# A change to a kernel

A Trainium2 kernel in raw Bass for eight cores. Each change is traced through the code before it is run; then its result is given, and at the end why.

## The inputs

From the reference program:

~~~python
kernel_name = 'mk_prb_d1_jaxref_1024_5ca4b2'
~~~

The reference program's inputs, by name, type and shape, before any split over the cores:

~~~text
L0_attn_x: float32 [4, 4096, 1024]
L0_attn_w_qkv: float32 [3072, 1024]
L0_attn_b_qkv: float32 [3072]
L0_attn_w_g1: float32 [64, 1024]
L0_attn_b_g1: float32 [64]
L0_attn_w_g2: float32 [1024, 64]
L0_attn_b_g2: float32 [1024]
L0_attn_w_out: float32 [1024, 1024]
L0_attn_b_out: float32 [1024]
L0_attn_ln_g: float32 [1024]
L0_attn_ln_b: float32 [1024]
L0_ffn_Wfc_s: float32 [1024, 4096]
L0_ffn_bfc_s: float32 [4096]
L0_ffn_Wproj_s: float32 [4096, 1024]
L0_ffn_bproj_s: float32 [1024]
L0_ffn_Wr: float32 [1024, 8]
L0_ffn_Wfc: float32 [8, 1024, 4096]
L0_ffn_bfc: float32 [8, 4096]
L0_ffn_Wproj: float32 [8, 4096, 1024]
L0_ffn_bproj: float32 [8, 1024]
~~~

## The kernel

This version passes the check below. Parts that the changes do not touch are left out, as marked.

~~~python
import numpy as np
import ml_dtypes
import concourse.bass as bass
import concourse.mybir as mybir
from concourse.bass_utils import run_bass_kernel_spmd
F32 = mybir.dt.float32
BF16 = mybir.dt.bfloat16
I32 = mybir.dt.int32
U32 = mybir.dt.uint32
AF = mybir.ActivationFunctionType
ALU = mybir.AluOpType
AX = mybir.AxisListType
B, SEQ, H = 4, 4096, 1024
T = 2048
NT = 16
NE = 8
EPS = 1e-5
CAP = 576
COL = CAP // 2
MAXPASS = 32
CF_BFC = 82
S_BANKS = (6, 7, 0, 1, 2, 3, 4, 5)
QUAD = 32
PJ_A = (4, 5, 6, 7, 0)
PJ_B = (1, 2, 3, 4, 5)
def build_nc():
    nc = bass.Bass("TRN2", target_bir_lowering=False)
    def din(name, shape, dtype=F32):
        return nc.dram_tensor(name, shape, dtype, kind="ExternalInput").ap()
# ... lines 30 to 44 left out
    d_xn = nc.dram_tensor("xn_dram", [T, H], BF16, kind="Internal").ap()
    d_list = nc.dram_tensor("list_dram", [128 * 128, 1], I32, kind="Internal").ap()
    d_tab = nc.dram_tensor("pass_dram", [MAXPASS, 2], I32, kind="Internal").ap()
    d_list2 = nc.dram_tensor("extra_list_dram", [MAXPASS, 128], I32, kind="Internal").ap()
    d_xo = nc.dram_tensor("extra_xn_dram", [MAXPASS, 128, H], BF16, kind="Internal").ap()
    d_y = nc.dram_tensor("y_dram", [NE * CAP + 1, H], F32, kind="Internal").ap()
    d_yo = nc.dram_tensor("y_extra_dram", [MAXPASS * 128 + 1, H], F32, kind="Internal").ap()
    d_out = nc.dram_tensor("out", [T, H], F32, kind="ExternalOutput").ap()
    BASE = 16512
    def A(name, shape, dtype, off):
        return nc.alloc_sbuf_tensor_at(name, shape, dtype, offset=BASE + off).ap()
    acc = [A(f"acc{i}", [128, H], F32, 4096 * i) for i in range(NT)]
    xs = [A(f"xs{i}", [128, H], F32, 4096 * i) for i in range(8)]
    ekT = [A(f"ekT{i}", [128, 8 * 512], BF16, 32768 + 8192 * i) for i in range(2)]
    vb = [A(f"vb{i}", [128, 4 * H], BF16, 49152 + 8192 * i) for i in range(2)]
    xnT = A("xnT", [128, 8 * T], BF16, 65536)
    RING = 98304
# ... lines 62 to 69 left out
    HB = 131072
# ... lines 71 to 74 left out
    RT = HB + 16384
    oneA = A("oneA", [128, 32 * 128], BF16, 0)
    oneB = A("oneB", [128, 32 * 256], BF16, 8192)
    lg_m1 = A("lg_m1", [128, 16], F32, RT)
    lg_m2 = A("lg_m2", [128, 16], F32, RT + 64)
    lg_d = A("lg_d", [128, 16], F32, RT + 128)
    lg_e = A("lg_e", [128, 16], F32, RT + 192)
    lg_den = A("lg_den", [128, 16], F32, RT + 256)
    lg_r = A("lg_r", [128, 32], F32, RT + 320)
    lg_eq = A("lg_eq", [128, 128], F32, RT + 512)
    lg_sc = A("lg_sc", [128, 128], F32, RT + 1024)
    oh1 = A("oh1", [128, 128], F32, RT + 1536)
    oh2 = A("oh2", [128, 128], F32, RT + 2048)
    lg2 = A("lg2", [128, 128], F32, RT + 2560)
    omask = A("omask", [128, 128], BF16, RT + 3072)
    tot = [A(f"tot{i}", [128, 24 * 8], F32, RT + 3584 + 768 * i) for i in range(2)]
    pos = A("pos", [128, 128], F32, RT + 5120)
    possel = A("possel", [128, 128], F32, RT + 5632)
    posk = A("posk", [128, 32], F32, RT + 6144)
    expk = A("expk", [128, 32], F32, RT + 6272)
    slf = [A(f"slf{i}", [128, 32], F32, RT + 6400 + 128 * i) for i in range(4)]
    inside = A("inside", [128, 32], F32, RT + 6912)
    sli = [A(f"sli{i}", [128, 32], I32, RT + 7040 + 128 * i) for i in range(3)]
    tb_n = A("tb_n", [128, 8], F32, RT + 7424)
    tb_g = A("tb_g", [128, 8], F32, RT + 7456)
    tb_i = A("tb_i", [128, 8], I32, RT + 7488)
    tb_f = A("tb_f", [128, 8], F32, RT + 7520)
    tb_ov = A("tb_ov", [128, 8], F32, RT + 7552)
    tb_c = [A(f"tb_c{i}", [128, 16], F32, RT + 7616 + 64 * i) for i in range(2)]
    tb_e = A("tb_e", [128, MAXPASS], F32, RT + 7744)
    tb_s = A("tb_s", [128, MAXPASS], F32, RT + 7872)
    tb_col = A("tb_col", [128, MAXPASS], F32, RT + 8000)
    tb_le = A("tb_le", [128, MAXPASS * 8], F32, RT + 8256)
    tb_lp = A("tb_lp", [128, MAXPASS * 8], F32, RT + 9280)
    s_sb = A("s_sb", [128, 512], F32, 163840)
    bvc = A("bvc", [128, 512], F32, 165888)
    xh = [A(f"xh{i}", [128, H], BF16, 163840 + 2048 * i) for i in range(2)]
    xnoT = [A(f"xnoT{i}", [128, 8 * 512], BF16, 167936 + 8192 * i) for i in range(2)]
    th = [A(f"th{i}", [128, 8 * 256], F32, 167936 + 8192 * i) for i in range(2)]
    ub = [A(f"ub{i}", [128, 128], F32, 184320 + 512 * i) for i in range(8)]
    brow_a = A("brow_a", [128, H], F32, 163840)
    brow_b = A("brow_b", [128, H], F32, 185344)
    ektm = [A(f"ektm{i}", [128, H], BF16, 184320 + 2048 * i) for i in range(4)]
    xnb = [A(f"xnb{i}", [128, H], BF16, 192512 + 2048 * i) for i in range(4)]
    xgT = A("xgT", [128, 8 * CAP], BF16, 167936)
    yst = [A(f"yst{i}", [128, 512], F32, 177152 + 2048 * i) for i in range(4)]
    bprow = A("bprow", [128, H], F32, 185344)
    xgs = [A(f"xgs{i}", [128, H], BF16, 190464 + 2048 * i) for i in range(5)]
    yg = [A(f"yg{i}", [128, H], F32, 167936 + 4096 * i) for i in range(4)]
    cursor = [200704]
    def C(name, shape, dtype, size):
        off = cursor[0]
        cursor[0] += (size + 31) // 32 * 32
        return A(name, shape, dtype, off)
    cf = C("packed_f32_sb", [128, CF_BFC + (NE + 1) * 32], F32, (CF_BFC + (NE + 1) * 32) * 4)
    bq_sb, bk_sb, bg2_sb, lng, lnb, revi = [cf[:, 8 * i:8 * i + 8] for i in range(6)]
    lane = cf[:, 48:49]
    bg1_sb = cf[0:64, 49:50]
    pit = cf[:, 50:50 + MAXPASS]
    bfc = cf[:, CF_BFC:CF_BFC + (NE + 1) * 32]
    ch = C("packed_bf16_sb", [128, 3 * 128], BF16, 768)
    ident, upper, iota = [ch[:, 128 * i:128 * i + 128] for i in range(3)]
    ones16 = C("ones16", [128, 128], BF16, 256)
    wr_sb = C("wr_sb", [128, 64], BF16, 128)
    wg1_sb = C("wg1_sb", [128, 512], BF16, 1024)
    wg2_sb = C("wg2_sb", [64, H], BF16, 2048)
    lgt = C("lgt", [128, 128], F32, 512)
    idx = C("idx", [128, 128], I32, 512)
    slots = C("slots", [128, 32], I32, 128)
    lcol = C("lcol", [128, 32], F32, 128)
    lrow = C("lrow", [128, 32], F32, 128)
    zrow = C("zrow", [8, 128], F32, 512)
    gsel = C("gsel", [128, 32], F32, 128)
    kmax = C("kmax", [128, 9 * 8], F32, 288)
    kbm = C("kbm", [128, 64], F32, 256)
    knb = C("knb", [128, 64], F32, 256)
    kz = C("kz", [128, 64], F32, 256)
    kdm = C("kdm", [128, 64], F32, 256)
    ksc = C("ksc", [128, 64], F32, 256)
    zsum = [C(f"zsum{i}", [128, 8], F32, 32) for i in range(2)]
    ztmp = C("ztmp", [128, 8], F32, 32)
    zinv = C("zinv", [128, 8], F32, 32)
    xst = [C(f"xst{i}", [128, 12], F32, 64) for i in range(4)]
    xmv = [C(f"xmv{i}", [128, 8], F32, 32) for i in range(2)]
# ... lines 159 to 175 left out
    otab = C("otab", [1, 2], I32, 32)
    oidx = C("oidx", [128, MAXPASS], I32, 4 * MAXPASS)
    obfc = C("obfc", [128, 32], F32, 128)
    assert cursor[0] <= 212864, cursor[0]
    psum = nc.alloc_psum_tensor("ps", [128, 8 * 512], F32).ap()
    def bank(b, n=512):
        return psum[:, b * 512:b * 512 + n]
    def bank16(b):
        return psum[:, b * 512:(b + 1) * 512].bitcast(BF16)
    def v3(ap, w):
        return ap.rearrange("p (c w) -> p c w", w=w)
    sem = nc.alloc_semaphore
    s_first = sem("first_constants_in")
    s_const = sem("constants_in")
    s_bv = sem("v_bias_in")
    s_half = sem("affine_rows_halved")
    s_set = sem("constants_set")
    s_x = [sem(f"x_tile{i}_in") for i in range(8)]
    s_xst = [sem(f"xn_tile{i}_stored") for i in range(4)]
    s_wr = sem("router_weights_in")
    s_wk = [sem(f"wk{i}_in") for i in range(4)]
    s_wv = [sem(f"wv{i}_in") for i in range(2)]
    s_wg = sem("gate_weights_in")
    s_wq = sem("wq_in")
    s_wo = sem("wo_in")
    s_vec = sem("vector_steps")
    s_act = sem("scalar_steps")
    s_pool = sem("gpsimd_steps")
    s_stat = sem("x_stats")
    s_rstd = sem("x_rstd")
    s_nmr = sem("x_shift")
    s_xn = sem("x_normalised")
    s_xtr = sem("xn_turned")
    s_xev = sem("xn_turned_copied")
    s_lg = sem("logits_made")
    s_lgc = sem("logits_copied")
    s_kmm = sem("k_tiles")
    s_vmm = sem("v_tiles")
    s_nb = sem("k_maxima")
    s_exp = sem("k_exponentials")
    s_vcp = sem("v_copied")
    s_ektr = sem("ek_turned")
    s_ekev = sem("ek_turned_copied")
    s_smm = sem("kv_products")
    s_sup = sem("kv_sums")
    s_dm = sem("k_max_steps")
    s_sc = sem("kv_rescales")
    s_kv = sem("kv_ready")
    s_rd = sem("router_difference")
    s_re = sem("router_exponential")
    s_mask = sem("expert_mask")
    s_pos = sem("positions_made")
    s_posc = sem("positions_taken")
    s_slot = sem("slots_ready")
    s_yz = sem("zero_row_stored")
    s_one = sem("list_selectors_made")
    s_lst = sem("lists_summed")
    s_idx = sem("lists_ready")
    s_ls = sem("lists_stored")
    s_tab = sem("pass_table")
    s_br = sem("bias_rows_in")
    s_brow = sem("bias_row_summed")
    s_badd = sem("bias_row_added")
    s_kz = sem("kv_cleared")
    s_xr = [sem(f"x_again{g}") for g in range(4)]
    s_qmm = sem("q_tiles")
    s_qact = sem("q_activated")
    s_ghm = sem("gate_hidden_made")
    s_ghc = sem("gate_hidden_copied")
    s_ao = sem("attn_tiles")
    s_y0 = sem("attn_rsqrt_guess")
    s_rs = sem("attn_rsqrt")
    s_xh = sem("attn_normalised")
    s_gmm = sem("gate_tiles")
    s_gact = sem("gate_activated")
    s_xt = sem("attn_turned")
    s_u = sem("attn_affine")
    s_gt = sem("attn_gated")
    s_om = sem("out_halves")
    s_oev = sem("out_added")
    s_xg = [sem(f"tokens{j}_in") for j in range(5)]
    s_xgtr = sem("tokens_turned")
    s_xgev = sem("tokens_turned_copied")
    s_ring = [sem(f"ring{r}_in") for r in range(4)]
# ... lines 260 to 296 left out
        def __init__(self, eng, s):
            self.eng, self.s, self.n = eng, s, 0
        def step(self, ins):
            ins.then_inc(self.s, 1)
            self.n += 1
        def settle(self):
            if self.n:
                self.eng.wait_ge(self.s, self.n)
# ... lines 305 to 311 left out
                eng.wait_ge(s_spj, 32 * c + 16 * (k - 1))
        elif k < 8:
            eng.wait_ge(s_fc, 32 * e + 4 * (k + 1))
        elif k % 4 < 3:
            eng.wait_ge(s_pjs, 6 * e + 3 * ((k - 8) // 4) + k % 4 + 1)
        else:
            eng.wait_ge(s_pj, 8 * e + 4 * ((k - 8) // 4) + 4)
    def block_source(u):
        if u < 128:
            e, k = u // 16 + 1, u % 16
            return d_wfc[e, k] if k < 8 else d_wpj[e, k - 8]
        c, k = (u - 128) // 4, (u - 128) % 4
        return d_wfc[0, 2 * c + k] if k < 2 else d_wpj[0, 4 * (k - 2) + c]
    def turn_steps(g):
        return (4, 5, 6, 7) if g == 1 else (0, 2, 4, 6) if g < 7 else ()
    def v_part(g, o):
        return (o % 4, o // 4) if g == 0 else (o // 2, o % 2)
    def k_bank(g, j):
        return 2 + j % 4 if g == 0 else 2 + j % 2
    def out_bank(i, half):
        return 7 if half == 0 else 6 if i < 10 else 5
    def nmr_count(g, t):
        return 4 * g + t + 1 if g < 2 else g + 7
    def rows(ap, r0, n):
        return ap[r0:r0 + n, :]
    def xn_target(i):
        if i < NT:
            return v3(xnT[:], T)[:, :, i * 128:(i + 1) * 128]
        return v3(xnoT[(i // 4) % 2][:], 512)[:, :, (i % 4) * 128:(i % 4) * 128 + 128]
    def xn_block(g, hc, t, n):
        if g < 4:
            c0 = hc * T + g * 512 + t * 128
            return xnT[:, c0:c0 + n]
        c0 = hc * 512 + t * 128
        return xnoT[g % 2][:, c0:c0 + n]
    def sync_program(eng):
        def load_x(i):
            eng.dma_start(xs[i % 8][:], rows(d_x, i * 128, 128)).then_inc(s_x[i % 8], 16)
        def store_xn(i):
            eng.wait_ge(s_xn, i + 1)
            eng.dma_start(rows(d_xn, i * 128, 128), xnb[i % 4][:]).then_inc(s_xst[i % 4], 16)
        for i in range(4):
            load_x(i)
        eng.dma_start(cf[:], d_cf).then_inc(s_const, 16)
        for i in range(4):
            store_xn(i)
        eng.wait_ge(s_wk[3], 16)
        for i in range(4, 8):
            load_x(i)
        for h in range(2):
            eng.dma_start(bvc[64 * h:64 * h + 64, :],
                          d_bv[h:h + 1, :].broadcast_to([64, 512])).then_inc(s_bv, 16)
        eng.wait_ge(s_wv[0], 16)
        for i in range(8, 12):
            load_x(i)
        for i in range(4, 24):
            if i < NT:
                store_xn(i)
            else:
                eng.wait_ge(s_xn, i + 1)
            load_x(i + 8)
        eng.wait_ge(s_xn, 32)
        eng.wait_ge(s_lst, 1)
        for i in range(8):
            eng.dma_start(acc[i][:], rows(d_x, i * 128, 128)).then_inc(s_xr[i // 4], 16)
        eng.wait_ge(s_smm, 64)
        for i in range(8, NT):
            eng.dma_start(acc[i][:], rows(d_x, i * 128, 128)).then_inc(s_xr[i // 4], 16)
        eng.wait_ge(s_idx, 1)
        eng.dma_start(d_list.rearrange("(p c) o -> p (c o)", c=128), idx[:]).then_inc(s_ls, 16)
        for e in range(NE):
            if e:
                eng.wait_ge(s_yev, 10 * e)
            else:
                eng.wait_ge(s_oev, 32)
            eng.dma_start(bprow[:], d_bpj[e + 1:e + 2, :].broadcast_to([128, H])
                          ).then_inc(s_bp, 16)
            for k in range(10 * e, 10 * e + 10):
                half, j = (k % 10) // 5, k % 5
                eng.wait_ge(s_yev, k + 1)
                n = 64 if j == 4 else 128
                r0 = e * CAP + j * 128
                eng.dma_start(
                    d_y[r0:r0 + n, half * 512:half * 512 + 512],
                    yst[k % 4][0:n, :]).then_inc(s_yst[k % 4], 16)
        eng.wait_ge(s_tab, 1)
        n_pass = eng.value_load(npass[0:1, 0:1])
        with eng.If(n_pass > 0):
            for b in range(4):
                eng.wait_ge(s_yst[b], 320)
            eng.wait_ge(s_pj, 64)
            eng.wait_ge(s_ls, 16)
            eng.dma_start(d_tab.rearrange("(a i) k -> a (i k)", a=1), tab[:]).then_inc(o_tab, 16)
            eng.wait_ge(o_tab, 16)
            eng.sem_inc(o_tab, -16)
            eng.wait_ge(o_zero, 1)
            eng.dma_start(d_list2, yst[0][0:MAXPASS, 0:128].bitcast(I32)).then_inc(o_yz, 16)
            eng.dma_start(d_yo[0:1, 0:512], yst[0][0:1, :]).then_inc(o_yz, 16)
            eng.dma_start(d_yo[0:1, 512:1024], yst[0][0:1, :]).then_inc(o_yz, 16)
            for n in range(2 * MAXPASS):
                eng.dma_start(
                    d_yo[1 + n // 2 * 128:129 + n // 2 * 128, n % 2 * 512:n % 2 * 512 + 512],
                    yst[0][:]).then_inc(o_yz, 16)
# ... lines 415 to 472 left out
    def gpsimd_program(eng):
# ... lines 474 to 482 left out
        def load_wk(i):
            eng.dma_start(wk_sb[:, i * 2048:(i + 1) * 2048],
                          d_wk[:, i * 2048:(i + 1) * 2048]).then_inc(s_wk[i], 16)
        def load_wv(i):
            eng.dma_start(wv_sb[:, i * 4096:(i + 1) * 4096],
                          d_wv[:, i * 4096:(i + 1) * 4096]).then_inc(s_wv[i], 16)
# ... lines 489 to 508 left out
        def fetch(u):
            if u >= 4:
                wait_block_used(eng, u - 4)
            eng.dma_start(ring[u % 4][:], block_source(u)).then_inc(s_ring[u % 4], 16)
        def gather(e, j):
            if e:
                eng.wait_ge(s_xgtr, 5 * e)
            eng.indirect_dma_start(
                out=xgs[j][:], out_offset=None, in_=d_xn,
                in_offset=bass.IndirectOffsetOnAxis(
                    idx[:, e * 16 + j:e * 16 + j + 1].bitcast(U32), 0)
            ).then_inc(s_xg[j], 16)
# ... lines 521 to 523 left out
        eng.wait_ge(s_xtr, 32)
        eng.wait_ge(s_smm, 64)
        for i in range(NT):
            r = i % 2
# ... lines 528 to 576 left out
        def gather_y(n):
            if n >= 4:
                eng.wait_ge(s_comb, n - 3)
            i, k = n // 2, n % 2
            eng.indirect_dma_start(
                out=yg[n % 4][:], out_offset=None, in_=d_y,
                in_offset=bass.IndirectOffsetOnAxis(
                    slots[:, 16 * k + i:16 * k + i + 1].bitcast(U32), 0)
            ).then_inc(s_yg[n % 4], 16)
# ... lines 586 to 603 left out
    def tensor_program(eng):
        logged = [0]
        turned = [0]
        def turn_x(i):
# ... lines 608 to 615 left out
            for hc in range(8):
                ins = eng.transpose(bank16(b)[:, hc * 128:(hc + 1) * 128],
                                    xnb[i % 4][:, hc * 128:(hc + 1) * 128], ident[:])
            ins.then_inc(s_xtr, 1)
            turned[0] = i + 1
        def logits(g, t):
            eng.wait_ge(s_xev, turned[0])
            if logged[0] == 0:
                eng.wait_ge(s_wr, 16)
            else:
                eng.wait_ge(s_lgc, logged[0])
            for hc in range(8):
                ins = eng.matmul(bank(0)[:, 0:8], xn_block(g, hc, t, 128),
                                 wr_sb[:, hc * 8:(hc + 1) * 8],
                                 start=(hc == 0), stop=(hc == 7))
            ins.then_inc(s_lg, 1)
            logged[0] += 1
        def k_tile(g, j):
            n = 8 * g + j
            if j == 0:
                eng.wait_ge(s_xev, 4 * (g + 1))
            if g == 0:
                eng.wait_ge(s_wk[j // 2], 16)
            if g:
                eng.wait_ge(s_exp, n - 1)
            elif j >= 4:
                eng.wait_ge(s_exp, j - 3)
            for hc in range(8):
                ins = eng.matmul(bank(k_bank(g, j)), wk_sb[:, j * H + hc * 128:j * H + hc * 128 + 128],
                                 xn_block(g, hc, 0, 512), start=(hc == 0), stop=(hc == 7))
            ins.then_inc(s_kmm, 1)
        def v_tile(g, o):
            n = 8 * g + o
            t, half = v_part(g, o)
            if g == 0 and o % 4 == 0:
                eng.wait_ge(s_wv[o // 4], 16)
            if n >= 2:
                eng.wait_ge(s_vcp, n - 1)
            else:
                eng.wait_ge(s_exp, 7 + o)
            for hc in range(8):
                ins = eng.matmul(bank(4 + o % 2), xn_block(g, hc, t, 128),
                                 wv_sb[:, half * 4096 + hc * 512:half * 4096 + hc * 512 + 512],
                                 start=(hc == 0), stop=(hc == 7))
            ins.then_inc(s_vmm, 1)
        def turn_ek(g, t):
            if g or t:
                eng.wait_ge(s_ekev, 4 * g + t)
            eng.wait_ge(s_exp, 8 * (g + 1))
            for c in range(8):
                ins = eng.transpose(
                    bank16(1)[:, c * 128:(c + 1) * 128],
                    ekT[g % 2][:, c * 512 + t * 128:c * 512 + t * 128 + 128], ident[:])
            ins.then_inc(s_ektr, 1)
        def kv_pair(g, c):
            if c == 0:
                eng.wait_ge(s_ekev, 4 * (g + 1))
                eng.wait_ge(s_vcp, 8 * (g + 1))
            if c % 4 == 0 and g:
                eng.wait_ge(s_sup, 2 * (g - 1) + c // 4 + 1)
            b, o = 6 + c // 4, (c % 4) * 128
            for t in range(4):
                ins = eng.matmul(bank(b)[:, o:o + 128], ektm[t][:, c * 128:(c + 1) * 128],
                                 vb[g % 2][:, t * H + c * 128:t * H + c * 128 + 128],
                                 start=(t == 0), stop=(t == 3))
            ins.then_inc(s_smm, 1)
        eng.wait_ge(s_first, 16)
        eng.wait_ge(s_set, 8)
        for t in range(4):
            turn_x(t)
        for j in range(8):
            k_tile(0, j)
            if j % 2:
                logits(0, j // 2)
        for o in range(8):
            v_tile(0, o)
            if o >= 5:
                turn_x(o - 1)
        turn_x(7)
        for g in range(1, 8):
            for j in range(8):
                if j in turn_steps(g):
                    turn_x(4 * (g + 1) + turn_steps(g).index(j))
                if g < 4 and j % 2:
                    logits(g, j // 2)
                if g == 5 and j == 1:
                    eng.wait_ge(s_mask, 1)
                    eng.wait_ge(s_xev, 25)
                    eng.matmul(bank(0)[:, 0:128], upper[:], omask[:], start=True, stop=True)
                    eng.matmul(bank(0)[:, 128:256], ones16[:], omask[:],
                               start=True, stop=True).then_inc(s_pos, 1)
                k_tile(g, j)
                if j < 4:
                    turn_ek(g - 1, j)
                else:
                    kv_pair(g - 1, 2 * (j - 4))
                    kv_pair(g - 1, 2 * (j - 4) + 1)
                v_tile(g, j)
                if g == 7:
                    if j == 0:
                        eng.wait_ge(s_xev, 32)
                    eng.wait_ge(s_one, 4 * (j + 1))
                    for n in range(4 * j, 4 * j + 4):
                        ins = eng.matmul(bank(0)[:, 0:256], oneA[:, n * 128:(n + 1) * 128],
                                         oneB[:, n * 256:(n + 1) * 256],
                                         start=(n == 0), stop=(n == 31))
        ins.then_inc(s_lst, 1)
        def q_tile(g, d, b):
            for hc in range(8):
                ins = eng.matmul(bank(b), wq_sb[:, d * H + hc * 128:d * H + hc * 128 + 128],
                                 xnT[:, hc * T + g * 512:hc * T + g * 512 + 512],
                                 start=(hc == 0), stop=(hc == 7))
            ins.then_inc(s_qmm, 1)
        def gate_tiles(u):
            m, c = u // 4, u % 4
            if u == 0:
                eng.wait_ge(s_sup, 15)
            elif u == 1:
                eng.wait_ge(s_sup, 16)
            elif u % 2 == 0 and 8 <= u < 28:
                eng.wait_ge(s_oev, u - 6)
            elif u % 2 and u >= 7:
                eng.wait_ge(s_oev, u - 6)
            else:
                eng.wait_ge(s_gact, 2 * (u - 1))
            eng.wait_ge(s_ghc, m // 2 + 1)
            for k in range(2):
                d = 2 * c + k
                ins = eng.matmul(bank(6 + u % 2)[:, k * 256:(k + 1) * 256],
                                 wg2_sb[:, d * 128:(d + 1) * 128],
                                 ghT[:, m * 256:(m + 1) * 256], start=True, stop=True)
            ins.then_inc(s_gmm, 1)
        eng.wait_ge(s_wq, 16)
        for j in range(8):
            if j < 2:
                eng.wait_ge(s_exp, 63 + j)
            else:
                eng.wait_ge(s_qact, j - 1)
            q_tile(0, j, 2 + j % 2)
            if j < 4:
                turn_ek(7, j)
            else:
                kv_pair(7, 2 * (j - 4))
                kv_pair(7, 2 * (j - 4) + 1)
        eng.wait_ge(s_wg, 32)
        for g in range(4):
            if g < 2:
                eng.wait_ge(s_vcp, 63 + g)
            else:
                eng.wait_ge(s_ghc, g - 1)
            for hc in range(8):
                ins = eng.matmul(bank(4 + g % 2)[0:64, :], wg1_sb[:, hc * 64:(hc + 1) * 64],
                                 xnT[:, hc * T + g * 512:hc * T + g * 512 + 512],
                                 start=(hc == 0), stop=(hc == 7))
            ins.then_inc(s_ghm, 1)
        for u in range(2):
            gate_tiles(u)
        def attn_tile(i):
            g, t = i // 4, i % 4
            eng.wait_ge(s_qact, 8 * (g + 1))
            if i == 0:
                eng.wait_ge(s_kv, 2)
                eng.wait_ge(s_idx, 1)
                eng.wait_ge(s_ekev, 32)
            elif i >= 2:
                eng.wait_ge(s_xh, i - 1)
            for c in range(8):
                o = 1024 * (i % 2) + c * 128
                ins = eng.matmul(psum[:, o:o + 128],
                                 qT[g % 2][:, c * 512 + t * 128:c * 512 + t * 128 + 128],
                                 kvbd[:, c * 128:(c + 1) * 128], start=True, stop=True)
            ins.then_inc(s_ao, 1)
        def turn_attn(i):
            eng.wait_ge(s_xh, i + 1)
            if i:
                eng.wait_ge(s_u, 8 * i)
            else:
                eng.wait_ge(s_ghc, 3)
            for c in range(8):
                ins = eng.transpose(bank16(4)[:, c * 128:(c + 1) * 128],
                                    xh[i % 2][:, c * 128:(c + 1) * 128], ident[:])
            ins.then_inc(s_xt, 1)
        def out_half(k, half):
            eng.wait_ge(s_gt, 8 * (k + 1))
            if k == 0 and half == 0:
                eng.wait_ge(s_wo, 16)
            if k < 14 and half == 0:
                eng.wait_ge(s_gact, 4 * (k + 2) + 4)
            elif k < 10:
                eng.wait_ge(s_gact, 4 * (k + 2) + 6)
            elif k == 10:
                eng.wait_ge(s_qact, 32)
            else:
                eng.wait_ge(s_oev, 2 * k - 1 + half)
            for c in range(8):
                ins = eng.matmul(bank(out_bank(k, half)), gT[k % 3][:, c * 128:(c + 1) * 128],
                                 wo_sb[:, half * 4096 + c * 512:half * 4096 + c * 512 + 512],
                                 start=(c == 0), stop=(c == 7))
            ins.then_inc(s_om, 1)
        def q_next(i, n):
            g, d = i // 4 + 1, 2 * (i % 4) + n
            if g == 1 and d == 0:
                eng.wait_ge(s_ghc, 4)
            else:
                eng.wait_ge(s_qact, 8 * g + d)
            q_tile(g, d, 5)
# ... lines 822 to 845 left out
        def turn_tokens(e, j, b):
            eng.wait_ge(s_xg[j], 16 * (e + 1))
            for hc in range(8):
                ins = eng.transpose(bank16(b)[:, hc * 128:(hc + 1) * 128],
                                    xgs[j][:, hc * 128:(hc + 1) * 128], ident[:])
            ins.then_inc(s_xgtr, 1)
        eng.wait_ge(s_gact, 64)
# ... lines 853 to 865 left out
        def fc_part(e, m, part, n):
            u = 16 * e + m // 4
            c0 = part * COL
            for c in range(8):
                w = ring[u % 4][:, c * 512 + (m % 4) * 128:c * 512 + (m % 4) * 128 + 128]
                ins = eng.matmul(bank(2 * (m % 2) + part, n), w,
                                 xgT[:, c * CAP + c0:c * CAP + c0 + n],
                                 start=(c == 0), stop=(c == 7))
            return ins
# ... lines 875 to 889 left out
        def tail_block(e, half, mg, rows):
            u = 16 * e + 8 + 4 * half + mg
            b = (PJ_B if half else PJ_A)[4]
            n = 128 // rows
            for ml in range(8):
                m, p = 8 * mg + ml, rows * (ml % n)
                eng.matmul(bank(b)[p:p + rows, :], hid[:, m * CAP + 512:m * CAP + 512 + rows],
                           ring[u % 4][:, ml * 512:(ml + 1) * 512],
                           start=(m < n), stop=(m >= 32 - n))
# ... lines 899 to 958 left out
        with eng.If(n_pass > 0):
            eng.wait_ge(s_yev, 80)
            with eng.Fori(0, n_pass):
                eng.wait_ge(o_ld, 48)
                eng.sem_inc(o_ld, -48)
                for hc in range(8):
                    ins = eng.transpose(bank16(6)[:, hc * 128:(hc + 1) * 128],
                                        xgs[0][:, hc * 128:(hc + 1) * 128], ident[:])
                ins.then_inc(o_tr, 1)
                eng.wait_ge(o_xev, 1)
# ... lines 969 to 1038 left out
    def vector_program(eng):
        vs = Steps(eng, s_vec)
        def x_stats(g, t):
# ... lines 1042 to 1049 left out
            ins = eng.bn_aggr(xmv[g % 2][:, 2 * t:2 * t + 2], xst[t][:])
            if t == 3 or g < 2:
                ins.then_inc(s_stat, 1)
            else:
                vs.step(ins)
        def x_shift(g, t, n):
            eng.wait_ge(s_rstd, nmr_count(g, t))
            if g >= 2:
                eng.wait_ge(s_xn, 4 * (g - 1))
            eng.scalar_tensor_tensor(
                xnm[g % 2][:, t:t + n], v3(xmv[g % 2][:], 2)[:, t:t + n, 0], -1.0,
                xrs[g % 2][:, t:t + n], ALU.mult, ALU.mult).then_inc(s_nmr, 1)
        def x_copy(i):
            eng.wait_ge(s_xtr, i + 1)
            b = i % 2 if i < 8 else 0
            eng.tensor_copy(xn_target(i), v3(bank16(b), 128)).then_inc(s_xev, 1)
        def over_c(ap):
            return v3(ap, 1).broadcast_to([128, 8, 64])
        def kv_scale(g):
            eng.wait_ge(s_sc, g)
            eng.wait_ge(s_sup, 2 * g)
            vs.step(eng.tensor_tensor(v3(s_sb[:], 64), v3(s_sb[:], 64),
                                      over_c(ksc[:, 8 * g:8 * g + 8]), ALU.mult))
        def kv_update(g, part):
            eng.wait_ge(s_smm, 8 * g + 4 * part + 4)
            if part == 0:
                vs.settle()
            for h in range(2):
                p = slice(64 * h, 64 * h + 64)
                dst = v3(s_sb[p, 256 * part:256 * part + 256], 64)
                src = v3(psum[p, 3072 + 512 * part:3584 + 512 * part], 128)[:, :, 64 * h:64 * h + 64]
                if g == 0:
                    ins = eng.tensor_copy(dst, src)
# ... lines 1083 to 1087 left out
        def z_update(g):
            eng.wait_ge(s_exp, 8 * (g + 1))
            if g == 0:
                vs.step(eng.tensor_copy(zsum[0][:], kz[:, 0:8]))
            else:
                eng.wait_ge(s_sc, g)
                vs.settle()
                vs.step(eng.tensor_tensor(ztmp[:], zsum[(g - 1) % 2][:],
                                          ksc[:, 8 * g:8 * g + 8], ALU.mult))
                vs.settle()
                vs.step(eng.tensor_tensor(zsum[g % 2][:], ztmp[:],
                                          kz[:, 8 * g:8 * g + 8], ALU.add))
        def k_max(g, j):
            n = 8 * g + j
            eng.wait_ge(s_kmm, n + 1)
            vs.step(eng.reduce_max(kbm[:, n:n + 1], bank(k_bank(g, j)), axis=AX.X))
            vs.settle()
            vs.step(eng.scalar_tensor_tensor(
                kmax[:, n + 8:n + 9], kbm[:, n:n + 1], bk_sb[:, j:j + 1],
                kmax[:, n:n + 1], ALU.add, ALU.max))
            vs.settle()
            eng.tensor_tensor(knb[:, n:n + 1], bk_sb[:, j:j + 1], kmax[:, n + 8:n + 9],
                              ALU.subtract).then_inc(s_nb, 1)
        def te(ap):
            return v3(ap, 8)
        def over_e(ap):
            return v3(ap, 1).broadcast_to([128, 16, 8])
        def over_t(ap):
            return ap.unsqueeze(1).broadcast_to([128, 16, 8])
# ... lines 1117 to 1129 left out
        def route_first():
            eng.wait_ge(s_lgc, 16)
            pick_top(lgt, lg_m1, oh1, 0)
            vs.step(eng.scalar_tensor_tensor(lg2[:], oh1[:], -1e30, lgt[:], ALU.mult, ALU.add))
        def route_second():
            pick_top(lg2, lg_m2, oh2, 1)
            eng.tensor_tensor(lg_d[:], lg_m2[:], lg_m1[:], ALU.subtract).then_inc(s_rd, 1)
            eng.tensor_tensor(omask[:], oh1[:], oh2[:], ALU.add).then_inc(s_mask, 1)
        def route_gates():
            eng.wait_ge(s_re, 1)
            vs.step(eng.tensor_scalar(lg_den[:], lg_e[:], 1.0, None, ALU.add))
            vs.settle()
            vs.step(eng.reciprocal(gsel[:, 0:16], lg_den[:]))
            vs.settle()
            vs.step(eng.tensor_tensor(gsel[:, 16:32], lg_e[:], gsel[:, 0:16], ALU.mult))
# ... lines 1145 to 1180 left out
        def route_selector(n):
            i = n % 16
            vs.step(eng.tensor_scalar(oneA[:, n * 128:(n + 1) * 128], iota[:], lrow[:, n:n + 1],
                                      None, ALU.is_equal))
            vs.step(eng.tensor_scalar(oneB[:, n * 256:n * 256 + 128], iota[:], lcol[:, n:n + 1],
                                      lane[:, 0:1], ALU.is_equal, ALU.mult))
            eng.tensor_scalar(oneB[:, n * 256 + 128:n * 256 + 256], iota[:], lcol[:, n:n + 1],
                              float(i), ALU.is_equal, ALU.mult).then_inc(s_one, 1)
        def route_lists():
            eng.wait_ge(s_lst, 1)
            vs.step(eng.tensor_copy(lg_sc[:], bank(0)[:, 0:128]))
            vs.settle()
            eng.scalar_tensor_tensor(idx[:], bank(0)[:, 128:256], 128.0, lg_sc[:],
                                     ALU.mult, ALU.add).then_inc(s_idx, 1)
        def pass_table():
            def over_i(ap):
                return ap.unsqueeze(1).broadcast_to([128, MAXPASS, 8])
# ... lines 1198 to 1216 left out
            last = tb_c[1]
            le, lp = v3(tb_le[:], 8), v3(tb_lp[:], 8)
            vs.step(eng.tensor_tensor(le, over_i(last[:, 8:16]),
                                      v3(pit[:], 1).broadcast_to([128, MAXPASS, 8]), ALU.is_le))
            vs.step(eng.tensor_scalar(tb_ov[:], last[:, 7:15], 128.0, 1.0 - 512.0,
                                      ALU.mult, ALU.add))
# ... lines 1223 to 1243 left out
            vs.step(eng.tensor_tensor(sloto[:], slf[2][:], slf[3][:], ALU.mult))
            vs.step(eng.tensor_copy(v3(tab[:], 2)[:, :, 0], tb_e[0:1, :]))
            vs.step(eng.tensor_copy(v3(tab[:], 2)[:, :, 1], tb_col[0:1, :]))
            vs.settle()
            eng.tensor_copy(npass[:], last[0:1, 15:16]).then_inc(s_tab, 1)
# ... lines 1249 to 1330 left out
        eng.wait_ge(s_sup, 16)
        vs.step(eng.tensor_tensor(v3(s_sb[:], 64), v3(s_sb[:], 64), over_c(zinv[:]), ALU.mult))
        vs.settle()
        eng.wait_ge(s_kz, 1)
        eng.wait_ge(s_bv, 32)
        for h in range(2):
            p = slice(64 * h, 64 * h + 64)
            eng.tensor_tensor(v3(kvbd[p, :], 128)[:, :, 64 * h:64 * h + 64], v3(s_sb[p, :], 64),
                              v3(bvc[p, :], 64), ALU.add).then_inc(s_kv, 1)
        def gate_attn(i):
            for d in range(8):
                eng.wait_ge(s_u, 8 * i + d + 1)
                eng.wait_ge(s_gact, 8 * (i // 2) + d + 1)
                if i >= 3 and d == 0:
                    eng.wait_ge(s_om, 2 * (i - 2))
                o = d * 256 + 128 * (i % 2)
                eng.scalar_tensor_tensor(gT[i % 3][:, d * 128:(d + 1) * 128],
                                         th[(i // 2) % 2][:, o:o + 128], 1.0, ub[d][:],
                                         ALU.add, ALU.mult).then_inc(s_gt, 1)
        def out_add(i, half):
            eng.wait_ge(s_xr[i // 4], 64)
            eng.wait_ge(s_om, 2 * i + half + 1)
            dst = acc[i][:, half * 512:half * 512 + 512]
            eng.tensor_tensor(dst, dst, bank(out_bank(i, half)), ALU.add).then_inc(s_oev, 1)
# ... lines 1355 to 1406 left out
        with eng.If(n_pass > 0):
# ... lines 1408 to 1410 left out
            with eng.Fori(0, n_pass):
                eng.wait_ge(o_tr, 1)
                eng.sem_inc(o_tr, -1)
                eng.tensor_copy(v3(xgT[:], CAP)[:, :, 0:128],
                                v3(bank16(6), 128)).then_inc(o_xev, 1)
                for u in range(16):
                    if u >= 2:
# ... lines 1418 to 1425 left out
                    eng.sem_inc(o_cast, 1)
                    if u == 12 or u == 15:
                        half = u // 14
                        eng.wait_ge(o_pj, 1)
# ... lines 1430 to 1444 left out
        def combine(n):
            i, k = n // 2, n % 2
            eng.wait_ge(s_yg[n % 4], 16 * (n // 4 + 1))
            if n:
                eng.wait_ge(s_comb, n)
            eng.scalar_tensor_tensor(acc[i][:], yg[n % 4][:],
                                     gsel[:, 16 * k + i:16 * k + i + 1], acc[i][:],
                                     ALU.mult, ALU.add).then_inc(s_comb, 1)
# ... lines 1453 to 1460 left out
            if n >= 4:
                eng.wait_ge(s_comb, min(32, 2 * (n // 4)))
            if n >= 80:
                eng.wait_ge(s_badd, NT)
            eng.tensor_tensor(dst, dst, bank(S_BANKS[n % 8]), ALU.add).then_inc(s_sadd, 1)
            if c < 2 and n % 4 == 3:
                m = 2 * (8 * c + (n % 32) // 4)
                eng.wait_ge(s_sadd, n + 1)
                combine(m)
                combine(m + 1)
            if n == 63:
                eng.wait_ge(s_br, 32)
                eng.tensor_tensor(brow_a[:], brow_a[:], brow_b[:], ALU.add).then_inc(s_brow, 1)
                eng.wait_ge(s_brow, 1)
            if 64 <= n < 80:
                eng.wait_ge(s_sadd, n + 1)
                eng.tensor_tensor(acc[i][:], acc[i][:], brow_a[:], ALU.add).then_inc(s_badd, 1)
    def scalar_program(eng):
        eng.dma_start(ch[:], d_ch).then_inc(s_first, 16)
        eng.wait_ge(s_set, 1)
        eng.activation(warm[:], epsc[:], AF.Ln)
        def x_rstd(g, t, n):
            k = nmr_count(g, t)
            eng.wait_ge(s_stat, k)
            if g >= 2:
                eng.wait_ge(s_nmr, nmr_count(g - 2, 3))
            eng.activation(xlv[g % 2][:, t:t + n], v3(xmv[g % 2][:], 2)[:, t:t + n, 1], AF.Ln,
                           bias=epsc[:]).then_inc(s_act, 1)
            eng.wait_ge(s_act, k)
            eng.activation(xrs[g % 2][:, t:t + n], xlv[g % 2][:, t:t + n], AF.Exp,
                           scale=-0.5).then_inc(s_rstd, 1)
        def x_apply(i):
            g, t = i // 4, i % 4
            eng.wait_ge(s_nmr, nmr_count(g, t))
            if i >= 4:
                eng.wait_ge(s_xtr, i - 3)
                if i - 4 < NT:
                    eng.wait_ge(s_xst[i % 4], 16 * ((i - 4) // 4 + 1))
            eng.activation(xnb[i % 4][:], xs[i % 8][:], AF.Identity,
                           bias=xnm[g % 2][:, t:t + 1],
                           scale=xrs[g % 2][:, t:t + 1]).then_inc(s_xn, 1)
        def ek_copy(g, t):
            eng.wait_ge(s_ektr, 4 * g + t + 1)
            eng.copy(ektm[t][:], bank16(1)).then_inc(s_ekev, 1)
        def k_exp(g, j):
            n = 8 * g + j
            eng.wait_ge(s_nb, n + 1)
            eng.activation(ekT[g % 2][:, j * 512:(j + 1) * 512], bank(k_bank(g, j)), AF.Exp,
                           bias=knb[:, n:n + 1], accum_out=kz[:, n:n + 1]).then_inc(s_exp, 1)
        def v_copy(g, o):
            n = 8 * g + o
            t, half = v_part(g, o)
            eng.wait_ge(s_vmm, n + 1)
            eng.copy(vb[g % 2][:, t * H + half * 512:t * H + half * 512 + 512],
                     bank(4 + o % 2)).then_inc(s_vcp, 1)
        eng.wait_ge(s_set, 8)
        for t in range(4):
            x_rstd(0, t, 1)
            x_apply(t)
        for j in range(8):
            k_exp(0, j)
        for o in range(8):
            v_copy(0, o)
            if 3 <= o < 7:
                x_rstd(1, o - 3, 1)
                x_apply(o + 1)
        for g in range(1, 8):
            for j in range(8):
                if g == 1 and j in (2, 6):
                    x_rstd(2 + j // 4, 0, 4)
                if 1 < g < 6 and j == 5:
                    x_rstd(g + 2, 0, 4)
                if j < 4:
                    ek_copy(g - 1, j)
                k_exp(g, j)
                v_copy(g, j)
                if g == 1 and 2 <= j < 6:
                    x_apply(8 + j - 2)
                if g == 1 and j >= 6:
                    x_apply(12 + j - 6)
                if 1 < g < 7 and j in (1, 3):
                    x_apply(4 * (g + 1) + 2 + j // 2)
                if 1 < g < 6 and j in (5, 7):
                    x_apply(4 * (g + 2) + (j - 5) // 2)
                if g == 4 and j == 4:
                    eng.wait_ge(s_rd, 1)
                    eng.activation(lg_e[:], lg_d[:], AF.Exp).then_inc(s_re, 1)
            eng.wait_ge(s_dm, g)
            eng.activation(ksc[:, 8 * g:8 * g + 8], kdm[:, 8 * g:8 * g + 8],
                           AF.Exp).then_inc(s_sc, 1)
        def q_act(g, d, b):
            eng.wait_ge(s_qmm, 8 * g + d + 1)
            eng.activation(qT[g % 2][:, d * 512:(d + 1) * 512], bank(b), AF.Silu,
                           bias=bq_sb[:, d:d + 1]).then_inc(s_qact, 1)
        def gate_acts(u):
            m, c = u // 4, u % 4
            eng.wait_ge(s_gmm, u + 1)
            if m >= 2:
                eng.wait_ge(s_gt, 8 * (2 * m - 2))
            for k in range(2):
                d = 2 * c + k
                eng.activation(th[m % 2][:, d * 256:(d + 1) * 256],
                               bank(6 + u % 2)[:, k * 256:(k + 1) * 256], AF.Tanh,
                               bias=bg2_sb[:, d:d + 1], scale=0.5).then_inc(s_gact, 1)
        def attn_affine(i):
            eng.wait_ge(s_xt, i + 1)
            for d in range(8):
                if i:
                    eng.wait_ge(s_gt, 8 * (i - 1) + d + 1)
                eng.activation(ub[d][:], bank16(4)[:, d * 128:(d + 1) * 128], AF.Identity,
                               bias=lnb[:, d:d + 1], scale=lng[:, d:d + 1]).then_inc(s_u, 1)
        def attn_norm(i):
            r = i % 2
            eng.wait_ge(s_rs, i + 1)
            if i >= 2:
                eng.wait_ge(s_xt, i - 1)
            eng.activation(xh[r][:], psum[:, 1024 * r:1024 * r + 1024], AF.Identity,
                           bias=anr[r][:], scale=arz[r][:]).then_inc(s_xh, 1)
        eng.wait_ge(s_const, 16)
        eng.wait_ge(s_half, 3)
        for j in range(8):
            q_act(0, j, 2 + j % 2)
            if j < 4:
                ek_copy(7, j)
        for g in range(4):
            eng.wait_ge(s_ghm, g + 1)
            eng.activation(ghT[:, g * 512:(g + 1) * 512], bank(4 + g % 2)[0:64, :], AF.Identity,
                           bias=bg1_sb[:]).then_inc(s_ghc, 1)
        for u in range(2):
            gate_acts(u)
        eng.wait_ge(s_kv, 2)
        for i in range(NT):
            if i < 12:
                q_act(i // 4 + 1, 2 * (i % 4), 5)
            if i:
                attn_affine(i - 1)
            if i < 15:
                gate_acts(2 + 2 * i)
            if i < 12:
                q_act(i // 4 + 1, 2 * (i % 4) + 1, 5)
            attn_norm(i)
            if i < 15:
                gate_acts(3 + 2 * i)
        attn_affine(NT - 1)
        def tokens_copy(e, j, b):
            eng.wait_ge(s_xgtr, 5 * e + j + 1)
            n = 64 if j == 4 else 128
            eng.copy(v3(xgT[:], CAP)[:, :, j * 128:j * 128 + n],
                     v3(bank16(b), 128)[:, :, 0:n]).then_inc(s_xgev, 1)
        eng.wait_ge(s_gt, 8 * (NT - 1) + 1)
        for j in range(5):
            tokens_copy(0, j, (6, 0, 1, 2, 6)[j])
        for e in range(NE):
            for m in range(32):
                eng.wait_ge(s_fc, 32 * e + m + 1)
                p0 = 1024 * (m % 2)
                eng.activation(
                    v3(hid[:, m * CAP:(m + 1) * CAP], COL),
                    v3(psum[:, p0:p0 + 1024], 512)[:, :, 0:COL], AF.Gelu_apprx_tanh,
                    bias=bfc[:, 32 * (e + 1) + m:32 * (e + 1) + m + 1]).then_inc(s_gelu, 1)
            if e < NE - 1:
                for j in range(5):
                    tokens_copy(e + 1, j, 6 + j % 2)
        n_pass = eng.value_load(npass[0:1, 0:1])
        with eng.If(n_pass > 0):
# ... lines 1626 to 1643 left out
        def _(eng):
            sync_program(eng)
        @block.gpsimd
        def _(eng):
            gpsimd_program(eng)
        @block.tensor
        def _(eng):
            tensor_program(eng)
        @block.vector
        def _(eng):
            vector_program(eng)
        @block.scalar
        def _(eng):
            scalar_program(eng)
    return nc
def _rows128(w, k):
    return w.reshape(k, 128, -1).transpose(1, 0, 2)
def _bias_tile(b, n):
    return np.ascontiguousarray(b.reshape(n, 128).T)
def kernel(L0_attn_x, L0_attn_w_qkv, L0_attn_b_qkv, L0_attn_w_g1, L0_attn_b_g1,
# ... lines 1664 to 1668 left out
    def arr(a):
        return np.asarray(a, dtype=f32)
    def flat(a):
        return np.ascontiguousarray(a.reshape(128, -1))
# ... lines 1673 to 1675 left out
    def by_dtile(w):
        return flat(_rows128(w.T, 8).reshape(128, 8, 8, 128).transpose(0, 2, 1, 3))
    def by_half(w):
        return flat(_rows128(w.T, 8).reshape(128, 8, 2, 512).transpose(0, 2, 1, 3))
# ... lines 1680 to 1691 left out
    def row(b):
        return np.ascontiguousarray(arr(b)[None, :])
    bg1 = np.zeros((128, 1), f32)
    bg1[:64, 0] = arr(L0_attn_b_g1)
    packed_f32 = np.ascontiguousarray(np.concatenate([
# ... lines 1697 to 1699 left out
        np.tile(np.arange(8, 0, -1, dtype=f32)[None], (128, 1)),
        np.arange(128, dtype=f32)[:, None], bg1,
        np.tile(np.arange(MAXPASS, dtype=f32)[None], (128, 1)), bfc_t], axis=1))
    packed_bf16 = np.ascontiguousarray(np.concatenate([
        np.eye(128, dtype=f32), np.triu(np.ones((128, 128), f32), 1),
        np.tile(np.arange(128, dtype=f32)[None], (128, 1))], axis=1)).astype(ml_dtypes.bfloat16)
# ... lines 1706 to 1731 left out
~~~

## The check

Each version is built for the chip and then run in the instruction-level simulator with its race detector on. The run must end, and the outputs must be finite and agree with the reference within bounds. A version can fail by a data race, a semaphore race, a deadlock, NaN or inf, wrong values, a read of memory that it has not written, or a refusal by the build. The simulator fills memory that was never written with NaN and refuses most reads of bytes that still belong to an earlier tile. The race detector takes semaphore waits and drains, with what follows from them, as order. Queue order serves between TensorE's matmuls and transposes, except in the row-tile case below; on another engine it does not order a compute instruction's write after an earlier compute instruction's read, whatever the distance. It also counts as data races, when nothing orders them, two engines on one PSUM bank and 32-partition quadrant, reads included; two matmuls from different row tiles of one tiling mode into one bank and quadrant; and two Pool instructions in which different Q7 cores both read or both write the same 16 partitions, the cores being counted from each operand's start partition. A wait on an engine's compute instruction covers its earlier compute instructions. Most reads of SBUF or PSUM bytes last written under another tensor's name are refused, padding included.

## Change 1, to the kernel above

~~~diff
--- before.py
+++ after.py
@@ -114,7 +114,8 @@
     ub = [A(f"ub{i}", [128, 128], F32, 184320 + 512 * i) for i in range(8)]
     brow_a = A("brow_a", [128, H], F32, 163840)
     brow_b = A("brow_b", [128, H], F32, 185344)
-    ektm = [A(f"ektm{i}", [128, H], BF16, 184320 + 2048 * i) for i in range(4)]
+    ekbig = A("ekbig", [128, 4 * H], BF16, 184320)
+    ektm = [ekbig[:, H * i:H * (i + 1)] for i in range(4)]
     xnb = [A(f"xnb{i}", [128, H], BF16, 192512 + 2048 * i) for i in range(4)]
     xgT = A("xgT", [128, 8 * CAP], BF16, 167936)
     yst = [A(f"yst{i}", [128, 512], F32, 177152 + 2048 * i) for i in range(4)]
@@ -214,8 +215,7 @@
     s_nb = sem("k_maxima")
     s_exp = sem("k_exponentials")
     s_vcp = sem("v_copied")
-    s_ektr = sem("ek_turned")
-    s_ekev = sem("ek_turned_copied")
+    s_ekt = sem("ek_turned")
     s_smm = sem("kv_products")
     s_sup = sem("kv_sums")
     s_dm = sem("k_max_steps")
@@ -350,6 +350,14 @@
         def store_xn(i):
             eng.wait_ge(s_xn, i + 1)
             eng.dma_start(rows(d_xn, i * 128, 128), xnb[i % 4][:]).then_inc(s_xst[i % 4], 16)
+        def turn_ek(g):
+            eng.wait_ge(s_exp, 8 * (g + 1))
+            if g:
+                eng.wait_ge(s_smm, 8 * g)
+            for j in range(8):
+                eng.dma_start_transpose(
+                    v3(ekbig[:], H)[:, :, j * 128:(j + 1) * 128],
+                    ekT[g % 2][:, j * 512:j * 512 + 512]).then_inc(s_ekt, 16)
         for i in range(4):
             load_x(i)
         eng.dma_start(cf[:], d_cf).then_inc(s_const, 16)
@@ -370,6 +378,10 @@
             else:
                 eng.wait_ge(s_xn, i + 1)
             load_x(i + 8)
+            if i % 4 == 3:
+                turn_ek((i - 7) // 4)
+        for g in range(5, 8):
+            turn_ek(g)
         eng.wait_ge(s_xn, 32)
         eng.wait_ge(s_lst, 1)
         for i in range(8):
@@ -658,18 +670,9 @@
                                  wv_sb[:, half * 4096 + hc * 512:half * 4096 + hc * 512 + 512],
                                  start=(hc == 0), stop=(hc == 7))
             ins.then_inc(s_vmm, 1)
-        def turn_ek(g, t):
-            if g or t:
-                eng.wait_ge(s_ekev, 4 * g + t)
-            eng.wait_ge(s_exp, 8 * (g + 1))
-            for c in range(8):
-                ins = eng.transpose(
-                    bank16(1)[:, c * 128:(c + 1) * 128],
-                    ekT[g % 2][:, c * 512 + t * 128:c * 512 + t * 128 + 128], ident[:])
-            ins.then_inc(s_ektr, 1)
         def kv_pair(g, c):
             if c == 0:
-                eng.wait_ge(s_ekev, 4 * (g + 1))
+                eng.wait_ge(s_ekt, 128 * (g + 1))
                 eng.wait_ge(s_vcp, 8 * (g + 1))
             if c % 4 == 0 and g:
                 eng.wait_ge(s_sup, 2 * (g - 1) + c // 4 + 1)
@@ -705,9 +708,7 @@
                     eng.matmul(bank(0)[:, 128:256], ones16[:], omask[:],
                                start=True, stop=True).then_inc(s_pos, 1)
                 k_tile(g, j)
-                if j < 4:
-                    turn_ek(g - 1, j)
-                else:
+                if j >= 4:
                     kv_pair(g - 1, 2 * (j - 4))
                     kv_pair(g - 1, 2 * (j - 4) + 1)
                 v_tile(g, j)
@@ -752,9 +753,7 @@
             else:
                 eng.wait_ge(s_qact, j - 1)
             q_tile(0, j, 2 + j % 2)
-            if j < 4:
-                turn_ek(7, j)
-            else:
+            if j >= 4:
                 kv_pair(7, 2 * (j - 4))
                 kv_pair(7, 2 * (j - 4) + 1)
         eng.wait_ge(s_wg, 32)
@@ -776,7 +775,6 @@
             if i == 0:
                 eng.wait_ge(s_kv, 2)
                 eng.wait_ge(s_idx, 1)
-                eng.wait_ge(s_ekev, 32)
             elif i >= 2:
                 eng.wait_ge(s_xh, i - 1)
             for c in range(8):
@@ -1499,9 +1497,6 @@
             eng.activation(xnb[i % 4][:], xs[i % 8][:], AF.Identity,
                            bias=xnm[g % 2][:, t:t + 1],
                            scale=xrs[g % 2][:, t:t + 1]).then_inc(s_xn, 1)
-        def ek_copy(g, t):
-            eng.wait_ge(s_ektr, 4 * g + t + 1)
-            eng.copy(ektm[t][:], bank16(1)).then_inc(s_ekev, 1)
         def k_exp(g, j):
             n = 8 * g + j
             eng.wait_ge(s_nb, n + 1)
@@ -1530,8 +1525,6 @@
                     x_rstd(2 + j // 4, 0, 4)
                 if 1 < g < 6 and j == 5:
                     x_rstd(g + 2, 0, 4)
-                if j < 4:
-                    ek_copy(g - 1, j)
                 k_exp(g, j)
                 v_copy(g, j)
                 if g == 1 and 2 <= j < 6:
@@ -1580,8 +1573,6 @@
         eng.wait_ge(s_half, 3)
         for j in range(8):
             q_act(0, j, 2 + j % 2)
-            if j < 4:
-                ek_copy(7, j)
         for g in range(4):
             eng.wait_ge(s_ghm, g + 1)
             eng.activation(ghT[:, g * 512:(g + 1) * 512], bank(4 + g % 2)[0:64, :], AF.Identity,
~~~

### Trace

1. Hunks in order.
- Layout: four `ektm{i}` tensors become one `ekbig` [128, 4*H] BF16 at 184320. `ektm[i]` is now a column slice of it.
- Semaphores: `s_ektr` and `s_ekev` go, `s_ekt` comes.
- `sync_program`: new `turn_ek(g)`, eight `dma_start_transpose` from `ekT[g % 2]` into `ekbig`, +16 each.
- Sync loop: `turn_ek((i - 7) // 4)` at `i % 4 == 3`, then `turn_ek(5..7)`.
- PE: `turn_ek` removed with its `s_ekev` and `s_exp` waits. `kv_pair` waits `s_ekt >= 128*(g+1)`.
- PE main loop and q loop: `turn_ek` calls removed, bank 1 transposes gone.
- `attn_tile(0)`: `s_ekev >= 32` removed.
- Scalar: `ek_copy` and its two call sites removed.

2. Space. Old: 4 tensors × 1024 × 2 = 8192 bytes, 184320 to 192512. New: 4096 × 2 = 8192 bytes, same range, ending where `xnb[0]` starts. `cursor` is untouched. `ektm[t]` is `ekbig[:, H*t:H*(t+1)]`, so DMA writes and matmul reads share the name `ekbig`.

3. Data placement. `ekT[g%2][:, j*512:j*512+512]` holds 128 features of tile j on partitions and 512 tokens on the free axis (`k_exp` writes it). The destination `v3(ekbig[:], H)[:, :, j*128:(j+1)*128]` is [128, 4, 128], at element t*1024 + j*128 + k. Does this match the old result? Old: `bank16(1)[:, c*128..]` = transpose of `ekT[:, c*512+t*128 ..+128]`, copied to `ektm[t]`; so `ektm[t][p, c*128+k] = ek[k, c*512 + t*128 + p]`. The 512-row transpose cut into four 128-row blocks, token t*128+p to partition p block t, gives exactly that. That block order is the natural reading of the 3-D output; the Trainium skill does not say it for this call. A different order would be wrong values. Left as residual risk.

4. Operand legality. The Trainium skill (DMA page, transpose constraints) wants HWDGE, an SBUF destination, 2-byte dtype, partitions a multiple of 16 and 32-byte alignment. Issuer is SP, dtype BF16, 128 partitions; byte offsets are 184320 + 2048t + 256j plus BASE 16512 = 32 × 516, all multiples of 32. The partition is dim 0 of both patterns. The source is SBUF; the constraint list restricts only the destination. No bar is found.

5. The same page warns of two transposing streams in flight silently corrupting each other. Is there a second one? The printed DMAs on scalar and gpsimd are plain loads and a plain gather; gpsimd is partly left out, but the diff adds nothing there. All transposes come from SP, one stream.

6. Read of `ekT` by the DMA. `eng.wait_ge(s_exp, 8 * (g + 1))`: g=0 → 8, g=3 → 32, g=7 → 64. `k_exp` alone increments `s_exp`, one per tile, so all eight tiles are written.

7. Overwrite of `ekT`. `k_exp(g, j)` rewrites the buffer that the DMA of g-2 read, and the `s_ektr` wait on scalar is gone. Does anything replace it? For g=2: `k_exp(2,0)` waits `s_nb >= 17`, vector waits `s_kmm >= 17`, and `k_tile(2,0)` stands on PE after `kv_pair(0,7)`. `kv_pair(0,0)` waited `s_ekt >= 128`, the full count of the eight DMAs. Same for g=7: `kv_pair(5,0)` waited 768 in iteration 6. That chain orders it.

8. Overwrite of `ekbig`. `if g: eng.wait_ge(s_smm, 8 * g)`: g=1 waits 8, all `kv_pair(0, c)`; g=7 waits 56. PE matmuls complete in order, so reads are over. Read side: g=0 waits 128, g=4 waits 640, g=7 waits 1024.

9. Shared semaphore. The Trainium skill warns that two DMAs in flight on one semaphore can meet a partial wait. Can increments of g+1 help meet 128*(g+1)? The DMAs of g+1 are issued after `s_smm >= 8*(g+1)`, which follows the wait for 128*(g+1). Within one g only the total of eight DMAs is waited for. Closed by the `s_smm` wait.

10. Deadlock on the SP queue: `turn_ek` now stands in front of loads and stores. Calls fall at i=7 (g=0), 11 (1), 15 (2), 19 (3), 23 (4).
- i=7: `s_xn >= 8` comes from `x_apply(7)` after `v_copy(0,6)`; `s_exp >= 8` was earlier. `kv_pair(0,0)` at PE g=1, j=4 gets its data.
- i=11: `s_xn >= 12` is `x_apply(11)` at scalar g=1, j=5. Tiles 16 to 19 are loading by then. `turn_ek(1)` needs `s_exp` 16 and `s_smm` 8, both from iteration 1. Behind it: store 12, needed by `x_apply(16)` at scalar g=2, j=5. Before it: stores 10 and 11, needed at g=2, j=1 and 3. Stores 8 and 9, needed by `x_apply(12)`, `x_apply(13)` at g=1, j=6 and 7, precede `turn_ek(1)`.

11. Continued.
- i=15: `s_xn` 16 is g=2, j=3. `turn_ek(2)` needs `s_exp` 24, `s_smm` 16. Stores 14 and 15, needed at g=3, precede it. Tiles 20 to 23 for `x_rstd(5)` at g=3, j=5 are loaded at i=12..15, before it.
- i=19: tiles 24 to 27 for `x_rstd(6)` at g=4, j=5 are issued after `turn_ek(2)` and before `turn_ek(3)`; the latter needs only `s_exp` 32 and `s_smm` 24.
- i=23: tiles 28 to 31 for `x_rstd(7)` at g=5, j=5 follow `turn_ek(3)`; `s_xn` 24 is scalar g=4, j=3. No cycle.
- Tail: `turn_ek(7)` needs `s_exp` 64 and `s_smm` 56, neither dependent on later SP work; the `acc` loads come afterwards.
The vector engine's order of `x_stats` is left out. Could it wait for tile 20 before `k_max(1,7)`? Previously tile 20 already needed `x_apply(12)`, after `k_exp(1,6)`, and scalar uses group 5 at g=3. Nothing printed suggests such an early read.

12. PSUM bank 1. Its only remaining early users are the odd `turn_x` and `x_copy` below tile 8. `attn_tile(0)` writes banks 0 and 1 after `s_idx >= 1`, a vector instruction well behind `x_copy(7)`, and that wait covers earlier vector work. Banks 2 and 3 at `attn_tile(1)` follow `s_qact >= 8`.

13. Did other waits lean on the removed `s_exp >= 8*(g+1)` on PE? `k_tile(g,0)` into bank 2 needs tile 8g-2 drained: `s_exp >= 8g-1` is its own wait. `v_tile(0,0)` and `(0,1)` wait 7 and 8 for banks 4 and 5. `q_tile(0,0)` waits 63. None leaned on it.

14. Later tenants of the moved region. `acc[8..11]` cover `ekT` at 32768 to 49152: loaded after `s_smm >= 64`, which follows `s_ekt` 1024, so DMA reads are done. `xgs[0]` at 190464 overlaps the tail of `ekbig`: gpsimd waits `s_smm >= 64`. `ub` is written by `attn_affine` after `s_kv >= 2`, which follows `s_sup >= 16` and hence the last products. Ordered.

15. Weighing. No race, cycle or stale read follows from the printed lines. The riskiest access is the transposing DMA into `ekbig`, closed by `s_smm >= 8*g` on one side and `s_ekt >= 128*(g+1)` on the other. What remains is the builder's treatment of an SBUF source with a 3-D output, and the left-out order of vector statistics. The forecast is a pass.

Verdict before the run: it passes the check (chance of passing: 77 in 100).

### Result

The version passed the check. It also gave the right result on a Trainium2 chip.

## Why change 1 passed

A near version read memory that it had not written, or went out of bounds:

~~~text
RuntimeError: Attempt to read data for sbuf tensor ektm0_149 (id: 112) accessed memory that's potentially conflicting with
  - ekbig_148 (line 55, 
~~~

From that version to this one:

~~~diff
--- before.py
+++ after.py
@@ -116,5 +116,5 @@
     brow_b = A("brow_b", [128, H], F32, 185344)
     ekbig = A("ekbig", [128, 4 * H], BF16, 184320)
-    ektm = [A(f"ektm{i}", [128, H], BF16, 184320 + 2048 * i) for i in range(4)]
+    ektm = [ekbig[:, H * i:H * (i + 1)] for i in range(4)]
     xnb = [A(f"xnb{i}", [128, H], BF16, 192512 + 2048 * i) for i in range(4)]
     xgT = A("xgT", [128, 8 * CAP], BF16, 167936)
~~~

The easiest place to break is the name under which the turned tile is read. The transposing DMA writes `v3(ekbig[:], H)[:, :, j * 128:(j + 1) * 128]`, and `kv_pair` reads `ektm[t][:, c * 128:(c + 1) * 128]`. The line `ektm = [ekbig[:, H * i:H * (i + 1)] for i in range(4)]` makes those reads slices of `ekbig`. The near version kept `A(f"ektm{i}", ..., 184320 + 2048 * i)`: the same 8192 bytes, but four other tensors. Its message names a read of `ektm0_149` conflicting with `ekbig_148`; the reader is likely the first matmul of `kv_pair(0, 0)`. The deciding rule is the check's own: most reads of bytes last written under another tensor's name are refused, and this matmul read is one of them.

Order holds in both directions. `eng.wait_ge(s_ekt, 128 * (g + 1))` is the full count of eight DMAs, and `eng.wait_ge(s_smm, 8 * g)` holds back the next group's DMAs until `ekbig` has been read. The second wait also keeps increments of two groups from mixing on `s_ekt`, the danger that the Trainium skill's DMA page describes. `ekT[g % 2]` is rewritten only after `k_tile(g, 0)`, which stands on PE behind `kv_pair(g - 2, 0)` and its wait. All printed DMA transposes come from SP, so the printed lines hold one transposing stream.

The trace in hindsight. The forecast was right. Step 2 decided the naming, and steps 7 to 9 the order. Step 13 is false in "k_tile(g,0) into bank 2 needs tile 8g-2 drained" for g=1: `k_bank(0, j)` is `2 + j % 4`, so bank 2 was last used by tile 4, and tile 6 used bank 4. The wait of 7 covers both, so the conclusion stands.

Steps 3 and 4 left open the block order of the 3-D output and the SBUF source; the simulator pass and the right result on the chip settle both. Step 11's view of the vector order rested on left-out `x_stats` lines and their callers, step 12's on partly left-out `turn_x`. Steps 5 and 14 leaned on the partly left-out `gpsimd_program`.

To carry over. When a DMA transpose into one large buffer replaces per-tile copies, check that readers slice that same tensor. Check also that one wait demands the full count of all its DMAs, and that another holds back the next group's DMAs until the reads are done.
